# A change to a kernel

A Trainium2 kernel in raw Bass. Each change is traced through the code before it is run; then its result is given, and at the end why.

## The inputs

From the reference program:

~~~python
kernel_name = 'mk_seq_preln_d2_jaxref_r4_ba83b3'
~~~

The reference program's inputs, by name, type and shape:

~~~text
L0_attn_x: float32 [8, 512, 256]
L0_attn_Wq: float32 [256, 256]
L0_attn_Aq: float32 [256, 8]
L0_attn_Bq: float32 [8, 256]
L0_attn_Wk: float32 [256, 256]
L0_attn_Ak: float32 [256, 8]
L0_attn_Bk: float32 [8, 256]
L0_attn_Wv: float32 [256, 256]
L0_attn_Av: float32 [256, 8]
L0_attn_Bv: float32 [8, 256]
L0_attn_Wp: float32 [256, 256]
L0_ffn_gate_w: float32 [8, 256]
L0_ffn_gate_bank: float32 [8, 256, 512]
L0_ffn_up_bank: float32 [8, 256, 512]
L0_ffn_down_bank: float32 [8, 512, 256]
L1_attn_W_in: float32 [3072, 256]
L1_attn_b_in: float32 [3072]
L1_attn_W_out: float32 [256, 1024]
L1_attn_b_out: float32 [256]
L1_ffn_w_gate: float32 [704, 256]
L1_ffn_w_up: float32 [704, 256]
L1_ffn_w_down: float32 [256, 704]
~~~

## The kernel

This version passes the check below. Parts that the changes do not touch are left out, as marked.

~~~python
from contextlib import ExitStack
import math
import numpy as np
import concourse.bass as bass
from concourse import mybir
from concourse.alu_op_type import AluOpType as ALU
ACT = mybir.ActivationFunctionType
AX = mybir.AxisListType
F32, F16, BF16 = mybir.dt.float32, mybir.dt.float16, mybir.dt.bfloat16
I32, U32 = mybir.dt.int32, mybir.dt.uint32
P = 128
B, T, D = 8, 512, 256
N_TOK = B * T
N_TILES = N_TOK // P
QT = T // P
C = D // P
HEADS = 16
GROUP_TILES = ((0, 1), (2,), (3,))
GROUP_COLS = [sum((i + 1) * P for i in g) for g in GROUP_TILES]
GROUPS = len(GROUP_TILES) * HEADS
EPS = 1e-5
NEG = -1.0e30
DH0 = D // HEADS
TERMS0 = 6 * DH0
W0_SCALE = 16.0
K0 = TERMS0 + 6
DH1 = 64
W1_SCALE = 64.0
V_SCALE = 16.0
E, H0 = 8, 512
W_SCALE = 16.0
SLOTS = N_TOK // P + E - 1
RAW_RING = 2
L1_PARTS = (SLOTS - 7) // 2
# ... lines 35 to 42 stand in the diff
DVE_ORDER = ("OMNWL", "OLWMN")
LAG_PH, LAG_PL = 3, 4
class Tally:
    def __init__(self, per):
        self.per, self.n, self.trip = per, 0, None
    def add(self, k=1):
        self.n += k
    def enter(self, trip):
        self.trip, self.mark = trip, self.n
    def leave(self, trips):
        assert self.n - self.mark == self.per, (self.n - self.mark, self.per)
        self.n, self.trip = self.mark + self.per * trips, None
    def value(self, back=0):
        v = self.n - back
        return v if self.trip is None else self.trip * self.per + v
def wait(eng, sem, value):
    if isinstance(value, int) and value <= 0:
        return
    eng.wait_ge(sem, value)
def layernorm_stats(block, stats, s_bn, n_bn, s_st, s_sd):
    mv, sd = stats["mv"], stats["sd"]
    @block.vector
    def _(dve):
        for t in range(N_TILES):
            if n_bn:
                wait(dve, s_bn, n_bn - N_TILES + t + 1)
            dve.bn_aggr(mv[:, t, :], stats["bn"][:, t, :]).then_inc(s_st, 1)
        dve.wait_ge(s_st, N_TILES)
        dve.tensor_scalar(sd[:, :], mv[:, :, 1], EPS, None, ALU.add).then_inc(s_st, 1)
        dve.wait_ge(s_sd, 1)
        dve.reciprocal(stats["rstd"][:, :], sd[:, :]).then_inc(s_sd, 1)
    @block.scalar
    def _(act):
        act.wait_ge(s_st, N_TILES + 1)
        act.activation(sd[:, :], sd[:, :], ACT.Sqrt).then_inc(s_sd, 1)
def attention(block, layer, x_sb, stats, consts, w, sem, sb, banks, aside=None):
    LAG_T, LAG_HI, LAG_LO, LAG_PV, LAG_WA, LAG_WV = LAGS[layer]
    LAG_OUT = LAG_PV + 3
    L1 = layer == 1
    if L1:
        AT_1 = (1, 2, 4, 6, 8, 12, 14, 15, 16, 18, 19, 21)
        AT_XT = (19, 20, 22, 23)
        AT_0 = (24, 26, 28, 30, 33, 34, 36, 38, 39, 40, 42, 43)
        AT_PROJ, YT_LAG = (55, 56, 57, 58), 1
    else:
        AT_1, AT_XT, AT_0 = (4, 8, 11, 14), (20, 22, 25, 26), (29, 32, 35, 38)
        AT_PROJ, YT_LAG = (57, 58, 60, 61), 3
    DH = DH1 if L1 else DH0
    HC = P // DH
    CHUNKS = HEADS // HC
    FILLS = 2 if L1 else 1
    QW = 128 if L1 else K0
    KW = 192 if L1 else K0
    VW = 130 if L1 else 51
    OW = 65 if L1 else 51
    PIECES = 12 if L1 else 4
    S, PT, W, ob = banks[0:2], banks[2:5], banks[5:7], banks[7]
    LOW = F16 if L1 else BF16
    ident_f, ident_b, ident_h, mask = consts["ident_f"], consts["ident_b"], consts["ident_h"], consts["mask"]
    ident_l = ident_h if L1 else ident_b
    q_stage = sb(f"q_stage{layer}", [P, 2, QT, 8, QW], LOW)
    k_stage = sb(f"k_stage{layer}", [P, 2, QT, 8, KW], LOW)
    v_stage = sb(f"v_stage{layer}", [P, 2, QT, 8, VW], LOW)
    stack = sb(f"stack{layer}", [P, 2, (1 + FILLS) * T], LOW)
    xn = sb(f"xn{layer}", [P, 2, D], F32)
    xnT = sb(f"xnT{layer}", [P, 2, C, T] if L1 else [P, C, T], F16 if L1 else F32)
    prob = [sb(f"prob{layer}_{g}", [P, n], F32) for g, n in enumerate(GROUP_COLS)]
    p_hi = [sb(f"p_hi{layer}_{g}", [P, 2, n], F16) for g, n in enumerate(GROUP_COLS)]
    p_lo = [sb(f"p_lo{layer}_{g}", [P, 2, n], F16) for g, n in enumerate(GROUP_COLS)]
    one = sb(f"one{layer}", [P, 1], F32)
    neg_max = sb(f"neg_max{layer}", [P, QT], F32)
    y = sb(f"y{layer}", [P, 2, QT, P], F32)
    yT = sb(f"yT{layer}", [P, CHUNKS, T], F32)
    rsum = sb(f"rsum{layer}", [P, 2 if L1 else 1, QT * (1 if L1 else HC)], F32)
    if L1:
        t_buf = sb("t_buf", [P, 4, 512], F32)
        xn_part = sb("xn_part", [P, 2, 2, D], F16)
        rope_u = sb("rope_u", [P, 2, 8, 64], F32)
        rope_w = sb("rope_w", [P, 8, 64], F32)
        rope_z = sb("rope_z", [P, 2, 8, 64], F32)
# ... lines 123 to 153 left out
    def work(k, last):
        out = []
        nxt = [] if last else [1]
        h, r = divmod(k, 3)
        if 0 <= k < GROUPS and r < FILLS:
            out += [("stack", 0, h + 1, r)] if h + 1 < HEADS else [("stack", 1, 0, r) for _ in nxt]
        out += [("piece", 0, 1, p) for p, at in enumerate(AT_1) if at == k]
        for _ in nxt:
            out += [("xT", 1, j) for j, at in enumerate(AT_XT) if at == k]
            out += [("piece", 1, 0, p) for p, at in enumerate(AT_0) if at == k]
        out += [("yT", 0, c) for c in range(CHUNKS) if k == 3 * (HC * (c + 1) - 1) + LAG_OUT + YT_LAG]
        out += [("proj", 0, i) for i, at in enumerate(AT_PROJ) if at == k]
        return out
    assert AT_PROJ[-1] - GROUPS < 3 * (HC - 1) + LAG_OUT + YT_LAG
    TAIL = AT_PROJ[-1] + 1 + LAG_WV
    FILLS_W = FILLS * HEADS + 2 * PIECES + QT + CHUNKS + QT
    assert FILLS_W % 2 == 0
# ... lines 171 to 183 left out
    def run(eng, prologue, slot, tallies, next_batch=lambda: None, besides=None):
        def batch(b, first, last):
            next_batch()
            for k in range(GROUPS):
                if first and besides:
                    besides(eng, k)
                slot(b, 0, k, last)
                if not first and k + GROUPS < TAIL:
                    slot(b, -1, k + GROUPS, False)
        prologue()
        batch(0, True, False)
        with eng.Fori(1, B - 1) as b:
            for t in tallies:
                t.enter(b - 1)
            batch(b, False, False)
        for t in tallies:
            t.leave(B - 2)
        batch(B - 1, False, True)
        for k in range(GROUPS, TAIL):
            slot(B - 1, 0, k, True)
    @block.tensor
    def _(pe):
        work_banks = Banks()
        def scores(b, h, g):
            G = b * GROUPS + 3 * h + g
# ... lines 209 to 225 left out
        def transpose_probs(b, h, g):
            G = b * GROUPS + 3 * h + g
# ... lines 228 to 233 left out
        def pv(b, h, g):
            G = b * GROUPS + 3 * h + g
            if g == 0:
                wait(pe, s_y if L1 else s_oev, b * HEADS + h)
                if h % 8 == 0:
                    wait(pe, s_piece, (2 * b + h // 8 + 1) * PIECES)
            wait(pe, s_lo, G + 1)
            off = 0
            for i in GROUP_TILES[g]:
                o = ob[:, i * OW:(i + 1) * OW]
                for kt in range(i + 1):
                    hi, lo = p_hi[g][:, h % 2, off:off + P], p_lo[g][:, h % 2, off:off + P]
                    off += P
                    v = v_stage[:, h // 8, kt, h % 8, :]
                    a, z = kt == 0, kt == i
                    if L1:
                        pe.matmul(o, hi, v[:, 0:65], start=a, stop=False)
                        pe.matmul(o, hi, v[:, 65:130], start=False, stop=False)
                        last = pe.matmul(o, lo, v[:, 0:65], start=False, stop=z)
                    else:
                        pe.matmul(o, hi, v[:, 0:51], start=a, stop=False)
                        last = pe.matmul(o[:, 0:34], lo, v[:, 0:34], start=False, stop=z)
            last.then_inc(s_pv, 1)
        taken = [None, None]
        def fill(cur, off, kind, *a):
# ... lines 259 to 288 left out
            elif kind == "piece":
# ... lines 290 to 298 left out
                if L1:
                    terms = [(x, w_, c) for x, w_ in ((0, 0), (0, 1), (1, 0)) for c in range(C)]
                    for k, (x, w_, c) in enumerate(terms):
# ... lines 302 to 308 left out
            elif kind == "yT":
                c, = a
                wait(pe, s_y, (b * HEADS + HC * (c + 1)) if L1 else (b * CHUNKS + c + 1))
                for i in range(QT):
                    last = pe.transpose(out[:, i * P:(i + 1) * P], y[:, c % 2, i, :], ident_f[:, :])
                taken[bank] = (s_yT, CHUNKS, off, c + 1)
            else:
                i, = a
                wait(pe, s_yT, (b + 1) * CHUNKS)
                for c in range(CHUNKS):
                    last = pe.matmul(out[:, 0:D], yT[:, c, i * P:(i + 1) * P], w["out"][:, c, :],
                                     start=c == 0, stop=c == CHUNKS - 1)
# ... lines 321 to 335 left out
        def slot(cur, off, k, last):
            b = cur + off
            for part in PE_ORDER[layer]:
                if part == "S" and k < GROUPS:
                    scores(b, k // 3, k % 3)
                elif part == "T" and 0 <= k - LAG_T < GROUPS:
                    transpose_probs(b, (k - LAG_T) // 3, (k - LAG_T) % 3)
                elif part == "P" and 0 <= k - LAG_PV < GROUPS:
                    pv(b, (k - LAG_PV) // 3, (k - LAG_PV) % 3)
# ... lines 345 to 349 left out
    def _(act):
        work_banks = Banks()
        def exp(b, h, g):
            G = b * GROUPS + 3 * h + g
# ... lines 354 to 361 left out
        def hi(b, h, g):
            G = b * GROUPS + 3 * h + g
# ... lines 364 to 366 left out
        def take(kind, b, *a):
# ... lines 368 to 393 left out
            elif kind == "yT":
                c, = a
                wait(act, s_fill, n)
                act.activation(yT[:, c, :], W[bank][:, :], ACT.Copy).then_inc(s_yT, 1)
# ... lines 398 to 423 left out
        def slot(cur, off, k, last):
            b = cur + off
            for part in ACT_ORDER[layer]:
# ... lines 427 to 429 left out
                elif part == "E" and k < GROUPS:
                    exp(b, k // 3, k % 3)
                elif part == "H" and 0 <= k - LAG_HI < GROUPS:
# ... lines 433 to 438 left out
    def _(dve):
        work_banks = Banks()
        def row_max(b, h, g):
            G = b * GROUPS + 3 * h + g
# ... lines 443 to 449 left out
        def lo(b, h, g):
            G = b * GROUPS + 3 * h + g
# ... lines 452 to 454 left out
        def take_out(b, h):
            wait(dve, s_pv, b * GROUPS + 3 * (h + 1))
            c = h // HC
            if L1:
# ... lines 459 to 461 left out
                wait(dve, s_yT, b * CHUNKS + c - 1)
# ... lines 463 to 465 left out
            else:
# ... lines 467 to 469 left out
                if h % HC == HC - 1:
                    m = b * CHUNKS + c
# ... lines 472 to 541 left out
        def slot(cur, off, k, last):
            b = cur + off
            h, r = divmod(k - LAG_OUT, 3)
            for part in DVE_ORDER[layer]:
                if part == "O" and r == 0 and 0 <= h < HEADS:
                    take_out(b, h)
                elif part == "M" and k < GROUPS:
                    row_max(b, k // 3, k % 3)
                elif part == "N" and k + 1 in AT_XT and not last:
                    normalize(b + 1, AT_XT.index(k + 1))
                elif part == "L" and 0 <= k - LAG_LO < GROUPS:
# ... lines 553 to 558 left out
    def _(pool):
# ... lines 560 to 574 left out
            half, p = a
            m = b * 2 * PIECES + half * PIECES + p
            wait(pool, s_taken, m + 1)
            j = p
            r, q = rest[:, p % 2, :, :], parts[:, p % 2, :, :, :]
            own(first_copy(q[:, :, 1, :], r))
            own(pool.tensor_tensor(q[:, :, 2, :], r, q[:, :, 1, :], ALU.subtract))
            wait(pool, s_st, b * HEADS - HEADS + 8 * half + 8)
            qs = q_stage[:, half, j, :, 0:TERMS0].rearrange("p h (t d) -> p h t d", d=DH0)
            ks = k_stage[:, half, j, :, 0:TERMS0].rearrange("p h (t d) -> p h t d", d=DH0)
            put = first_copy
            for dst, src, n_parts in ((0, 0, 3), (3, 0, 2), (5, 0, 1)):
                put(qs[:, :, dst:dst + n_parts, :], q[:, 0:8, src:src + n_parts, :])
                put = copy
            for dst, part, times in ((0, 0, 3), (3, 1, 2), (5, 2, 1)):
                copy(ks[:, :, dst:dst + times, :], q[:, 8:16, part:part + 1, :].to_broadcast([P, 8, times, DH0]))
            wait(pool, s_pv, 3 * (b * HEADS - HEADS + 8 * half + 8))
            fin = first_copy(v_stage[:, half, j, :, :].rearrange("p h (t d) -> p h t d", d=17)[:, :, :, 0:16],
                             q[:, 16:24, :, :])
            fin.then_inc(s_piece, 1)
        def rotate(b, half, p):
            t, j = piece_parts(p)
            if t == 2:
                return
            m = b * 2 * PIECES + half * PIECES + p
            n = b * 16 + 8 * half + p
            src = t_buf[:, p % 4, :].rearrange("p (h d) -> p h d", d=64)
            sin = w["sin"][:, t, j, :]
            wait(pool, s_taken, m + 1)
            wait(pool, s_z, n)
            pool.tensor_tensor(rope_w[:, :, 0:32], src[:, :, 32:64],
                               sin[:, 0:32].unsqueeze(1).to_broadcast([P, 8, 32]), ALU.mult)
            own(pool.tensor_tensor(rope_w[:, :, 32:64], src[:, :, 0:32],
                                   sin[:, 32:64].unsqueeze(1).to_broadcast([P, 8, 32]), ALU.mult))
            wait(pool, s_u, n + 1)
            wait(pool, s_piece, m - (1 if p >= 2 else 5))
            pool.tensor_tensor(rope_z[:, p % 2, :, :], rope_u[:, p % 2, :, :], rope_w[:, :, :], ALU.add).then_inc(s_z, 1)
        def piece_lo(b, half, p):
            m = b * 2 * PIECES + half * PIECES + p
            t, j = piece_parts(p)
            wait(pool, s_ph, m + 1)
            if t == 2:
                v = v_stage[:, half, j, :, :]
                pool.tensor_tensor(v[:, :, 65:129], t_buf[:, p % 4, :].rearrange("p (h d) -> p h d", d=64), v[:, :, 0:64],
                                   ALU.subtract).then_inc(s_piece, 1)
            else:
                stage = (q_stage, k_stage)[t][:, half, j, :, :]
                pool.tensor_tensor(stage[:, :, 64:128], rope_z[:, p % 2, :, :], stage[:, :, 0:64],
                                   ALU.subtract).then_inc(s_piece, 1)
        def prologue():
            vs = v_stage[:, :, :, :, :]
            pool.memset(one[:, :], 1.0).then_inc(s_one, 1)
            pool.wait_ge(s_one, 1)
            if L1:
                for half in range(2):
                    pool.memset(vs[:, half, :, :, 64:65].rearrange("p t h o -> p (t h) o"), V_SCALE)
                    last = pool.memset(vs[:, half, :, :, 129:130].rearrange("p t h o -> p (t h) o"), 0.0)
            else:
                for half in range(2):
                    v3 = vs[:, half, :, :, :].rearrange("p t h (s d) -> p (t h) s d", d=17)
                    pool.memset(v3[:, :, 0, 16:17], 1.0)
                    pool.memset(v3[:, :, 1:3, 16:17], 0.0)
                    for stage, table in ((q_stage, w["alibi_q"]), (k_stage, w["alibi_k"])):
                        last = copy(stage[:, half, :, :, TERMS0:K0], table[:, :, 8 * half:8 * half + 8, :])
            last.then_inc(s_const, 1)
            for p in range(PIECES):
                if L1:
                    rotate(0, 0, p)
                    piece_lo(0, 0, p)
                else:
                    take("piece", 0, 0, p)
        def slot(cur, off, k, last):
            b = cur + off
            if L1:
                for ahead, half, p in pieces(k - LAG_PL, last):
                    piece_lo(b + ahead, half, p)
                for ahead, half, p in pieces(k - LAG_WV, last):
                    rotate(b + ahead, half, p)
            else:
                for ahead, half, p in pieces(k - LAG_WV, last):
# ... lines 655 to 663 stand in the diff
    VW = 32
    TERMS = [(a, b, c) for a, b in ((0, 0), (0, 1), (1, 0)) for c in range(C)]
    KT_COLS = [(QT - kt) * P for kt in range(QT)]
    T_GROUPS = (((0, 0), (1, 0), (2, 0), (3, 0)), ((1, 1), (2, 1), (3, 1), (3, 3)), ((2, 2), (3, 2)))
    KT_AT = {0: 0, 1: 512, 3: 896, 2: 1024}
    T_AT = (0, 512, 1024, 1280)
    IN_GROUP = {i: (g, sum((j + 1) * P for j in tiles if j < i)) for g, tiles in enumerate(GROUP_TILES) for i in tiles}
    S, PT, W, ob = banks[0:2], banks[2:5], banks[5:7], banks[7]
    ident_f, ident_b, mask = consts["ident_f"], consts["ident_b"], consts["mask"]
    q_stage = sb("q_stage0", [P, 2, QT, 8, K0], BF16)
    k_stage = sb("k_stage0", [P, 2, QT, 8, K0], BF16)
    v_stage = sb("v_stage0", [P, 2, QT, 8, VW], F32)
    stack = sb("stack0", [P, 2, 2 * T], BF16)
    xn = sb("xn0", [P, 2, D], F32)
    xnT = sb("xnT0", [P, 2, C, T], F16)
    prob = [sb(f"prob0_{g}", [P, 2, n], F32) for g, n in enumerate(GROUP_COLS)]
    probT = sb("probT0", [P, 2, 4, T_AT[3]], F32)
    one = sb("one0", [P, 1], F32)
    neg_max = sb("neg_max0", [P, QT], F32)
    oT = sb("oT0", [P, T], F32)
    y = sb("y0", [P, 2, QT, P], F32)
    yT = sb("yT0", [P, 2, CHUNKS, T], F16)
    rsum = sb("rsum0", [P, QT * 4], F32)
    parts = sb("parts", [P, 2, 16, 3, DH], BF16)
    rest = sb("rest", [P, 2, 16, DH], F32)
    s_scores = sem("scores_ready")
    s_max = sem("max_ready")
    s_exp = sem("probs_ready")
    s_pt = sem("probs_transposed")
    s_pta = sem("probsT_first_taken")
    s_ptv = sem("probsT_rest_taken")
    s_pv = sem("quad_pv_ready")
    s_oT = sem("quad_outT_taken")
    s_st = sem("stack_filled")
    s_stev = [sem("stack_even_ready"), sem("stack_odd_ready")]
    s_fill = sem("work_filled")
    s_taken = sem("piece_taken")
    s_v = sem("values_ready")
    s_xn = sem("xn_ready")
    s_piece = sem("piece_staged")
    s_ph = sem("piece_hi_ready")
    s_pool = sem("pool_step")
    s_y = sem("quad_y_ready")
    s_rs = sem("row_sums_inverted")
    s_xnTh = sem("xnT_high_ready")
    s_xnT = sem("xnT_ready")
    s_yTh = sem("yT_high_ready")
    s_yT = sem("yT_ready")
    s_proj = sem("x_updated")
    s_const = sem("stages_prepared")
    s_one = sem("one_ready")
    def work(k, last):
        out = []
        nxt = [] if last else [1]
        h, r = divmod(k, 3)
        if 0 <= k < GROUPS and r == 0:
            out += [("stack", 0, h + 1)] if h + 1 < HEADS else [("stack", 1, 0) for _ in nxt]
        out += [("piece", 0, 1, p) for p, at_ in enumerate(AT_1) if at_ == k]
        out += [("values", 0, j) for j, at_ in enumerate(AT_V) if at_ == k]
        for _ in nxt:
# ... lines 724 to 733 stand in the diff
    class Banks:
        def __init__(self):
            self.bank = 0
            self.t = Tally(FILLS_W - HEADS)
        def next(self, kind):
            self.bank = 1 - self.bank
            if kind != "stack":
                self.t.add()
            return self.bank, self.t.value()
    def run(eng, prologue, slot, tallies, next_batch=lambda: None):
        def batch(b, first, last):
            next_batch()
            for k in range(GROUPS):
                slot(b, 0, k, last)
                if not first and k + GROUPS < TAIL:
                    slot(b, -1, k + GROUPS, False)
        prologue()
        batch(0, True, False)
        with eng.Fori(1, B - 1) as b:
            for t in tallies:
                t.enter(b - 1)
            batch(b, False, False)
        for t in tallies:
            t.leave(B - 2)
        batch(B - 1, False, True)
        for k in range(GROUPS, TAIL):
            slot(B - 1, 0, k, True)
    @block.tensor
    def _(pe):
        work_banks = Banks()
        def scores(b, h, g):
            G = b * GROUPS + 3 * h + g
            if g == 0:
                wait(pe, s_stev[h % 2], b * (HEADS // 2) + h // 2 + 1)
            wait(pe, s_exp, G - 1)
            off = 0
            for i in GROUP_TILES[g]:
                L = (i + 1) * P
                out = S[(3 * h + g) % 2][:, off:off + L]
                pe.matmul(out, stack[0:K0, h % 2, i * P:(i + 1) * P], stack[0:K0, h % 2, T:T + L], start=True, stop=False)
                last = pe.matmul(out[:, L - P:L], ident_b[:, :], mask[:, :], start=False, stop=True)
                off += L
            last.then_inc(s_scores, 1)
        def transpose_probs(b, h, r):
            H = b * HEADS + h
            if r == 0:
                wait(pe, s_exp, 3 * (H + 1))
                wait(pe, s_pta, H)
            else:
                wait(pe, s_ptv, 2 * H - 2 + r)
            for n, (i, kt) in enumerate(T_GROUPS[r]):
                g, off = IN_GROUP[i]
                last = pe.transpose(PT[r][:, n * P:(n + 1) * P],
                                    prob[g][:, h % 2, off + kt * P:off + (kt + 1) * P], ident_f[:, :])
            last.then_inc(s_pt, 1)
        def pv(b, c, part):
# ... lines 790 to 804 stand in the diff
            b = cur + off
            bank, _ = work_banks.next(kind)
            if taken[bank]:
                s, per, ago, c = taken[bank]
                wait(pe, s, (cur + ago) * per + c)
            out = W[bank][:, :]
            if kind == "stack":
                h, = a
                if h % 8 == 0:
                    wait(pe, s_piece, (2 * b + h // 8 + 1) * PIECES)
                for stage, col in ((q_stage, 0), (k_stage, T)):
                    for j in range(QT):
                        last = pe.transpose(out.bitcast(BF16)[0:K0, col + j * P:col + (j + 1) * P],
                                            stage[:, h // 8, j, h % 8, :], ident_b[:, :])
                last.then_inc(s_st, 1)
                taken[bank] = (s_stev[h % 2], HEADS // 2, off, h // 2 + 1)
                return
            if kind == "xT":
                j, = a
                wait(pe, s_xn, b * QT + j + 1)
                for c in range(C):
                    last = pe.transpose(out[:, c * P:(c + 1) * P], xn[:, j % 2, c * P:(c + 1) * P], ident_f[:, :])
                taken[bank] = (s_xnT, QT, off, j + 1)
            elif kind == "piece":
                half, j = a
                wait(pe, s_xnT, b * QT + j + 1)
                for n, (x_, w_, c) in enumerate(TERMS):
                    last = pe.matmul(out[:, 0:256], xnT[:, x_, c, j * P:(j + 1) * P],
                                     w["in"][:, w_, c, half * 384:half * 384 + 256],
                                     start=n == 0, stop=n == len(TERMS) - 1)
                taken[bank] = (s_taken, 2 * PIECES, off, half * PIECES + j + 1)
            elif kind == "values":
                j, = a
                for n, (x_, w_, c) in enumerate(TERMS):
                    last = pe.matmul(out[:, 0:256].rearrange("p (f n) -> p f n", f=2), xnT[:, x_, c, j * P:(j + 1) * P],
                                     w["in"][:, w_, c, :].rearrange("p (f n) -> p f n", f=2)[:, :, 256:384],
                                     start=n == 0, stop=n == len(TERMS) - 1)
                taken[bank] = (s_v, QT, off, j + 1)
            elif kind == "oT":
                c, = a
                wait(pe, s_oT, b * QUADS + c + 1)
                for i in range(QT):
                    last = pe.transpose(out[:, i * P:(i + 1) * P], oT[:, i * P:(i + 1) * P], ident_f[:, :])
                taken[bank] = (s_y, QUADS, off, c + 1)
            elif kind == "yT":
                c, = a
                wait(pe, s_y, b * QUADS + 2 * c + 2)
                for i in range(QT):
                    last = pe.transpose(out[:, i * P:(i + 1) * P], y[:, c % 2, i, :], ident_f[:, :])
                taken[bank] = (s_yT, CHUNKS, off, c + 1)
            else:
                i, = a
                wait(pe, s_yT, (b + 1) * CHUNKS)
                for n, (y_, w_, c) in enumerate(TERMS):
                    last = pe.matmul(out[:, 0:D], yT[:, y_, c, i * P:(i + 1) * P], w["out"][:, w_, c, :],
                                     start=n == 0, stop=n == len(TERMS) - 1)
                taken[bank] = (s_proj, QT, off, i + 1)
            last.then_inc(s_fill, 1)
        def next_batch():
            for bank in range(2):
                if taken[bank]:
                    s, per, ago, c = taken[bank]
                    taken[bank] = (s, per, ago - 1, c)
        def prologue():
            pe.wait_ge(s_const, 1)
            for j in range(QT):
                fill(0, 0, "xT", j)
            for p in range(PIECES):
                fill(0, 0, "piece", 0, p)
            fill(0, 0, "stack", 0)
        def slot(cur, off, k, last):
            b = cur + off
            if k < GROUPS:
                scores(b, k // 3, k % 3)
            if 0 <= k - LAG_T < GROUPS:
# ... lines 880 to 888 stand in the diff
        work_banks = Banks()
        def exp(b, h, g):
            wait(act, s_max, b * GROUPS + 3 * h + g + 1)
            if g == 0:
                wait(act, s_pt, 3 * (b * HEADS + h - 1))
            off = 0
            for i in GROUP_TILES[g]:
                L = (i + 1) * P
                last = act.activation(prob[g][:, h % 2, off:off + L], S[(3 * h + g) % 2][:, off:off + L], ACT.Exp, bias=neg_max[:, i:i + 1])
                off += L
            last.then_inc(s_exp, 1)
        def take_probs(b, h):
            H = b * HEADS + h
            wait(act, s_pt, 3 * H + 1)
            wait(act, s_pv, b * QUADS + h // 4 - 1)
            act.activation(probT[:, (h // 4) % 2, h % 4, T_AT[0]:T_AT[1]], PT[0][:, :], ACT.Copy).then_inc(s_pta, 1)
        def take_out(b, c):
            Q = b * QUADS + c
            wait(act, s_pv, Q + 1)
            wait(act, s_y, Q)
            act.activation(oT[:, :], ob[:, :], ACT.Copy).then_inc(s_oT, 1)
        def take(kind, b, *a):
            bank, n = work_banks.next(kind)
            if kind == "stack":
                h, = a
                if h % 2 == 0:
                    wait(act, s_st, b * HEADS + h + 1)
                    wait(act, s_scores, 3 * (b * HEADS + h - 1))
                    act.activation(stack[0:K0, 0, :], W[bank][:, :].bitcast(BF16)[0:K0, :], ACT.Copy).then_inc(s_stev[0], 1)
            elif kind == "xT":
                j, = a
                wait(act, s_fill, n)
                act.activation(xnT[:, 0, :, j * P:(j + 1) * P],
                               W[bank][:, 0:D].rearrange("p (c n) -> p c n", c=C), ACT.Copy).then_inc(s_xnTh, 1)
            elif kind == "piece":
                half, p = a
                m = b * 8 + half * 4 + p
                wait(act, s_fill, n)
                wait(act, s_piece, m - 1)
                act.activation(parts[:, p % 2, :, 0, :],
                               W[bank][:, 0:256].rearrange("p (h d) -> p h d", d=DH), ACT.Copy,
                               scale=1.0 / W0_SCALE).then_inc(s_ph, 1)
            elif kind == "values":
                j, = a
                wait(act, s_fill, n)
                wait(act, s_pv, b * QUADS)
                act.activation(v_stage[:, :, j, :, 0:DH], W[bank][:, 0:256].rearrange("p (f h d) -> p f h d", f=2, d=DH),
                               ACT.Copy, scale=1.0 / W0_SCALE).then_inc(s_v, 1)
            elif kind == "yT":
                c, = a
                wait(act, s_fill, n)
                act.activation(yT[:, 0, c, :], W[bank][:, :], ACT.Copy).then_inc(s_yTh, 1)
        def prologue():
            for j in range(QT):
                take("xT", 0, j)
            for p in range(PIECES):
                take("piece", 0, 0, p)
            take("stack", 0, 0)
        def slot(cur, off, k, last):
            b = cur + off
            h, r = divmod(k - LAG_T - LAG_EV, 3)
            if r == 0 and 0 <= h < HEADS:
# ... lines 951 to 957 stand in the diff
                take(kind, b + ahead, *a)
        run(act, prologue, slot, [work_banks.t])
    @block.vector
    def _(dve):
        work_banks = Banks()
        def row_max(b, h, g):
            G = b * GROUPS + 3 * h + g
            wait(dve, s_scores, G + 1)
            off = 0
            for i in GROUP_TILES[g]:
                L = (i + 1) * P
                last = dve.tensor_reduce(neg_max[:, i:i + 1], S[(3 * h + g) % 2][:, off:off + L], AX.X, ALU.max, negate=True)
                off += L
            last.then_inc(s_max, 1)
        def take_probs(b, h, r):
            H = b * HEADS + h
            wait(dve, s_pt, 3 * H + r + 1)
            wait(dve, s_pv, b * QUADS + h // 4 - 1)
            dve.tensor_copy(probT[:, (h // 4) % 2, h % 4, T_AT[r]:T_AT[r + 1]],
                            PT[r][:, 0:T_AT[r + 1] - T_AT[r]]).then_inc(s_ptv, 1)
        def take(kind, b, *a):
            bank, n = work_banks.next(kind)
            if kind == "stack":
                h, = a
                if h % 2:
                    wait(dve, s_st, b * HEADS + h + 1)
                    wait(dve, s_scores, 3 * (b * HEADS + h - 1))
                    dve.tensor_copy(stack[0:K0, 1, :], W[bank][:, :].bitcast(BF16)[0:K0, :]).then_inc(s_stev[1], 1)
            elif kind == "piece":
                half, p = a
                m = b * 2 * PIECES + half * PIECES + p
                wait(dve, s_fill, n)
                wait(dve, s_piece, m - 1)
                dve.wait_ge(s_ph, m + 1)
                dve.scalar_tensor_tensor(out=rest[:, p % 2, :, :], in0=W[bank][:, 0:256].rearrange("p (h d) -> p h d", d=DH),
                                         scalar=1.0 / W0_SCALE, in1=parts[:, p % 2, :, 0, :],
                                         op0=ALU.mult, op1=ALU.subtract).then_inc(s_taken, 1)
            elif kind == "xT":
                j, = a
                wait(dve, s_xnTh, b * QT + j + 1)
                dve.tensor_tensor(xnT[:, 1, :, j * P:(j + 1) * P], W[bank][:, 0:D].rearrange("p (c n) -> p c n", c=C),
                                  xnT[:, 0, :, j * P:(j + 1) * P], ALU.subtract).then_inc(s_xnT, 1)
            elif kind == "yT":
                c, = a
                wait(dve, s_yTh, b * CHUNKS + c + 1)
                dve.tensor_tensor(yT[:, 1, c, :], W[bank][:, :], yT[:, 0, c, :], ALU.subtract).then_inc(s_yT, 1)
            elif kind == "oT":
                c, = a
                Q = b * QUADS + c
                o = W[bank][:, :].rearrange("p (i j d) -> p i j d", j=4, d=VW)
                wait(dve, s_fill, n)
                dve.reciprocal(rsum[:, :].rearrange("p (i j) -> p i j", j=4), o[:, :, :, DH]).then_inc(s_rs, 1)
                wait(dve, s_rs, Q + 1)
                wait(dve, s_yT, b * CHUNKS + c // 2 - 1)
                half = (c % 2) * 4 * DH
                dve.tensor_tensor(y[:, (c // 2) % 2, :, half:half + 4 * DH].rearrange("p i (j d) -> p i j d", d=DH),
                                  o[:, :, :, 0:DH],
                                  rsum[:, :].rearrange("p (i j) -> p i j", j=4).unsqueeze(3).to_broadcast([P, QT, 4, DH]),
                                  ALU.mult).then_inc(s_y, 1)
            elif kind == "proj":
                i, = a
                tile = b * QT + i
                wait(dve, s_fill, n)
                x_tile = x_sb[:, bass.ds(tile, 1), :].rearrange("p o d -> p (o d)")
                dve.scalar_tensor_tensor(out=x_tile, in0=W[bank][:, 0:D], scalar=1.0 / W0_SCALE, in1=x_tile,
                                         op0=ALU.mult, op1=ALU.add).then_inc(s_proj, 1)
                wait(dve, s_proj, tile + 1)
                dve.bn_stats(stats["bn"][:, bass.ds(tile, 1), :].rearrange("p o d -> p (o d)"),
                             x_sb[:, bass.ds(tile, 1), :].rearrange("p o d -> p (o d)"))
        def normalize(b, j):
            tile = b * QT + j
            wait(dve, s_xnT, tile - 1)
            dve.tensor_scalar(xn[:, j % 2, :], x_sb[:, bass.ds(tile, 1), :].rearrange("p o d -> p (o d)"),
                              stats["mv"][:, bass.ds(tile, 1), 0], stats["rstd"][:, bass.ds(tile, 1)],
                              ALU.subtract, ALU.mult).then_inc(s_xn, 1)
        def prologue():
            for j in range(QT):
                normalize(0, j)
                take("xT", 0, j)
            for p in range(PIECES):
                take("piece", 0, 0, p)
            take("stack", 0, 0)
        def slot(cur, off, k, last):
            b = cur + off
            if k < GROUPS:
                row_max(b, k // 3, k % 3)
            if k + 1 in AT_XT and not last:
                normalize(b + 1, AT_XT.index(k + 1))
            for kind, ahead, *a in work(k - LAG_WV, last):
                take(kind, b + ahead, *a)
            h, r = divmod(k - LAG_T - LAG_EV, 3)
# ... lines 1049 to 1131 left out
def l1_attention(nc, x_sb, stats, consts, pos, ys, l1, raw_scope, sem, psb, scope):
# ... lines 1133 to 1138 left out
    s_sum = [sem(f"results_added{b}") for b in range(B)]
# ... lines 1140 to 1194 left out
    def act_aside(act, k):
        if k == 16:
            roots(act, GROUP_B)
        if k == GROUPS - 1:
            roots(act, GROUP_C)
    def dve_aside(dve, k):
# ... lines 1201 to 1207 left out
        if k == GROUPS - 2:
            variances(dve, GROUP_C)
        if k == GROUPS - 1:
# ... lines 1211 to 1242 left out
def moe_route(nc, d, x_sb, stats, ident_f, sem, sb, s_ln, xs, raw, w_gu, w_dn, pos, tile_expert, banks):
# ... lines 1244 to 1277 left out
    assert GU_LEN == 2 * DN_LEN
# ... lines 1279 to 1286 left out
    after = range(ALONG, E * W_PIECES)
    with nc.Block() as block:
# ... lines 1289 to 1299 left out
        def _(dve):
            def weights_low(k):
                (raw_, lo), (_, hi) = cut(*divmod(k, W_PIECES), 1), cut(*divmod(k, W_PIECES), 0)
# ... lines 1303 to 1398 left out
        def _(act):
            def weights_high(k):
                e, q = divmod(k, W_PIECES)
# ... lines 1402 to 1425 left out
def moe_experts(nc, d, l1, ident_h, sem, sb, xs, ys, w_gu, w_dn, tile_expert, banks):
    HC = H0 // P
# ... lines 1428 to 1449 left out
    assert TAIL - HEAD == 2 * L1_PARTS and HEAD == 6
    def run(eng, step):
        for s in range(-1, HEAD):
            step(s, s % 2, s // 2)
        with eng.Fori(0, (TAIL - HEAD) // 2) as i:
# ... lines 1455 to 1460 left out
    with nc.Block() as block:
        @block.sync
        def _(sp):
# ... lines 1464 to 1476 left out
            with sp.Fori(0, (TAIL - HEAD) // 2) as i:
# ... lines 1478 to 1485 left out
        def _(pe):
            def products(banks_, n, x, w, e):
                terms = [(a, b, c) for a, b in ((0, 0), (0, 1), (1, 0)) for c in range(n)]
                for k, (a, b, c) in enumerate(terms):
# ... lines 1490 to 1585 left out
def fp4_ffn(nc, d, x_sb, stats, consts, sem, tensors, s_ln, out_view):
# ... lines 1587 to 1591 left out
    with ExitStack() as scope:
# ... lines 1593 to 1600 left out
        with ExitStack() as inner, nc.Block() as block:
# ... lines 1602 to 1640 left out
            def _(dve):
# ... lines 1642 to 1652 left out
                for n_m, (m, width) in enumerate(MATRICES):
# ... lines 1654 to 1669 left out
            def _(pe):
                for u, (m, i, k) in enumerate(units):
# ... lines 1672 to 1690 left out
            def _(act):
# ... lines 1692 to 1695 left out
                for u, (m, i, k) in enumerate(units):
# ... lines 1697 to 1711 left out
            def _(pool):
                for n_m, (m, width) in enumerate(MATRICES):
# ... lines 1714 to 1753 left out
        assert (TAIL - HEAD) % 2 == 0
        def run(eng, step):
            for s in range(-AHEAD, HEAD):
                step(s, s % 2)
            with eng.Fori(0, (TAIL - HEAD) // 2) as i:
# ... lines 1759 to 1768 left out
        with nc.Block() as block:
            @block.tensor
            def _(pe):
                PASSES = ((0, 0), (0, 1), (1, 0))
                def step(s, r):
# ... lines 1774 to 1788 left out
                    if on(s):
                        wait(pe, s_xl, s + 1)
                        for j, (n0, n1) in enumerate(PIECES):
                            wait(pe, s_h, s * NP - NP + j + 1)
                            terms = [(a, b, c) for a, b in PASSES for c in range(C)]
                            for k, (a, b, c) in enumerate(terms):
# ... lines 1795 to 1807 left out
            def _(act):
                def step(s, r):
# ... lines 1810 to 1820 left out
                    if on(s):
                        for j, (n0, n1) in enumerate(PIECES):
# ... lines 1823 to 1909 left out
            def _(sp):
                with sp.Fori(0, N_TILES) as t:
# ... lines 1912 to 1914 left out
def build(nc, d, out):
    with ExitStack() as ctx:
# ... lines 1917 to 1928 left out
        s_x = [sem(f"x_loaded{b}") for b in range(B)]
# ... lines 1930 to 1940 left out
        with ExitStack() as scope:
# ... lines 1942 to 1953 left out
            with nc.Block() as block:
# ... lines 1955 to 1962 left out
                def _(sp):
                    for b in range(B):
# ... lines 1965 to 1989 left out
                def _(dve):
# ... lines 1991 to 2001 left out
                    for n, (raw_, parts_) in enumerate(((w_out_raw, w_out), (w_raw, w_in))):
# ... lines 2003 to 2011 left out
            with nc.Block() as block:
                attention0(block, x_sb, stats, consts, {"in": w_in, "out": w_out, "alibi_q": al_q, "alibi_k": al_k},
                           lambda n: sem(n + "_a0"), psb, banks, LAGS0, AT0)
# ... lines 2015 to 2057 left out
def kernel(L0_attn_x, L0_attn_Wq, L0_attn_Aq, L0_attn_Bq, L0_attn_Wk, L0_attn_Ak, L0_attn_Bk, L0_attn_Wv, L0_attn_Av,
# ... lines 2059 to 2077 left out
    out = nc.dram_tensor("out", (B, T, D), F32, kind="ExternalOutput").ap()
    build(nc, d, out)
    return run_bass_kernel_spmd(nc, [arrays], core_ids=[0]).results[0]["out"]
~~~

## The check

Each version is built for the chip and then run in the instruction-level simulator with its race detector on. The run must end, and the outputs must be finite and agree with the reference within bounds. A version can fail by a data race, a semaphore race, a deadlock, NaN or inf, wrong values, a read of memory that it has not written, or a refusal by the build. The simulator fills memory that was never written with NaN and refuses most reads of bytes that still belong to an earlier tile.

## Change 1, to the kernel above

~~~diff
--- before.py
+++ after.py
@@ -35,8 +35,8 @@
 GU_LEN, DN_LEN = 2 * D // P * H0, H0 // P * D
 H1 = 704
 FP4_BLOCK = 16
-LAGS0 = (4, 1, 14)
-AT0 = ((1, 4, 7, 10), (13, 16, 19, 22), (23, 24, 26, 27), (31, 34, 37, 40), 26, 29, (68, 73, 76, 77))
+LAGS0 = (4, 1)
+AT0 = ((1, 4, 7, 10), (13, 16, 19, 22), (24, 27, 30, 33), (31, 34, 37, 40), (17, 20, 23), 24, 26, (63, 66), (73, 76, 91, 94))
 LAGS = ((2, 2, 3, 4, 0, 1), (2, 2, 3, 4, 0, 1))
 PE_ORDER = ("STFP", "STPF")
 ACT_ORDER = ("HEW", "PHWE")
@@ -655,9 +655,10 @@
                     take("piece", b + ahead, half, p)
         run(pool, prologue, slot, [chain], besides=aside and aside[2])
 def attention0(block, x_sb, stats, consts, w, sem, sb, banks, lags, at):
-    LAG_T, LAG_EV, LAG_PV = lags
+    LAG_T, LAG_EV = lags
     LAG_WA, LAG_WV = 0, 1
-    AT_1, AT_V, AT_XT, AT_0, AT_OT, AT_YT, AT_PROJ = at
+    AT_1, AT_V, AT_XT, AT_0, AT_PV, AT_OUT, AT_OT, AT_YT, AT_PROJ = at
+    PV_KT = ((0,), (1,), (2, 3))
     DH, HC = DH0, 8
     CHUNKS, QUADS = HEADS // HC, HEADS // 4
     PIECES = 4
@@ -724,10 +725,10 @@
             out += [("xT", 1, j) for j, at_ in enumerate(AT_XT) if at_ == k]
             out += [("piece", 1, 0, p) for p, at_ in enumerate(AT_0) if at_ == k]
         out += [("oT", 0, c) for c in range(QUADS) if k == 12 * c + AT_OT]
-        out += [("yT", 0, c) for c in range(CHUNKS) if k == 24 * c + 12 + AT_YT]
+        out += [("yT", 0, c) for c, at_ in enumerate(AT_YT) if at_ == k]
         out += [("proj", 0, i) for i, at_ in enumerate(AT_PROJ) if at_ == k]
         return out
-    assert AT_PROJ[-1] - GROUPS < 12 + AT_YT
+    assert AT_PROJ[-1] - GROUPS < AT_YT[0]
     TAIL = AT_PROJ[-1] + 1 + LAG_WV
     FILLS_W = HEADS + 2 * PIECES + QT + QT + QUADS + CHUNKS + QT
     assert FILLS_W % 2 == 0
@@ -790,15 +791,16 @@
             Q = b * QUADS + c
             if part == 0:
                 wait(pe, s_oT, Q)
-                wait(pe, s_v, (b + 1) * QT)
                 wait(pe, s_pta, 4 * (Q + 1))
-                wait(pe, s_ptv, 8 * (Q + 1))
-            for kt in ((0, 3), (1, 2))[part]:
+            else:
+                wait(pe, s_ptv, 8 * Q + 6 + part)
+            wait(pe, s_v, b * QT + PV_KT[part][-1] + 1)
+            for kt in PV_KT[part]:
                 for j in range(4):
                     last = pe.matmul(ob[32 * j:32 * j + VW, kt * P:T], v_stage[:, c // 2, kt, 4 * (c % 2) + j, :],
                                      probT[:, c % 2, j, KT_AT[kt]:KT_AT[kt] + KT_COLS[kt]],
-                                     start=kt == 0, stop=kt == 2, tile_position=(0, 32 * j))
-            if part == 1:
+                                     start=kt == 0, stop=kt == QT - 1, tile_position=(0, 32 * j))
+            if part == 2:
                 last.then_inc(s_pv, 1)
         taken = [None, None]
         def fill(cur, off, kind, *a):
@@ -880,9 +882,10 @@
                 transpose_probs(b, (k - LAG_T) // 3, (k - LAG_T) % 3)
             for kind, ahead, *a in work(k, last):
                 fill(cur, off + ahead, kind, *a)
-            c, part = divmod(k - 9 - LAG_PV, 12)
-            if 0 <= c < QUADS and part < 2:
-                pv(b, c, part)
+            for part, at_ in enumerate(AT_PV):
+                c, r = divmod(k - at_, 12)
+                if r == 0 and 0 <= c < QUADS:
+                    pv(b, c, part)
         run(pe, prologue, slot, [work_banks.t], next_batch)
     @block.scalar
     def _(act):
@@ -951,7 +954,7 @@
                 take_probs(b, h)
             if k < GROUPS:
                 exp(b, k // 3, k % 3)
-            c, r = divmod(k - 11 - LAG_PV, 12)
+            c, r = divmod(k - AT_OUT, 12)
             if r == 0 and 0 <= c < QUADS:
                 take_out(b, c)
             for kind, ahead, *a in work(k - LAG_WA, last):
~~~

### Trace

1. The hunks in order.
- Constants: `LAGS0` loses `LAG_PV`. `AT_XT` moves from (23, 24, 26, 27) to (24, 27, 30, 33). New values: `AT_PV` = (17, 20, 23), `AT_OUT` = 24, `AT_OT` = 26, `AT_YT` = (63, 66), `AT_PROJ` = (73, 76, 91, 94).
- Unpacking, and `PV_KT = ((0,), (1,), (2, 3))`.
- `work`: yT chunk c at `AT_YT[c]` (before: 41 and 65). New assert, new `TAIL`. Touches `y`, `yT`, W banks, `s_y`, `s_yT`, `s_fill`.
- `pv`: three parts, new waits on `s_ptv` and `s_v`, order kt 0, 1, 2, 3, `s_pv` after part 2. Touches `ob`, `probT`, `v_stage`.
- PE `slot`: part p of quad c at k = 12c + `AT_PV[p]`.
- ACT `slot`: `take_out` at 12c + 24.

2. Build checks. Nine names, nine entries in `AT0`. The assert gives 94 − 48 = 46 < 63. `TAIL` = 96, so tail slots 48..95 pair with k = 0..47 of the next batch. The last DVE take, `work(k - LAG_WV)` at 95, reaches 94. `FILLS_W` = 16+8+4+4+4+2+4 = 42, even, and each fill still occurs once per batch. No buffer shape changes.

3. Which `probT` columns does each part read? T group 0 holds kt 0 (columns 0:512, ACT, `s_pta`). Group 1 holds kt 1 at 512:896 and tile (3,3) at 896:1024. Group 2 holds kt 2 at 1024:1280. DVE gives two `s_ptv` increments per head. For Q = 0, part 1 waits for 7, which is r = 1 of head 3, and part 2 waits for 8, which is r = 2 of head 3. Part 0 waits `s_pta` ≥ 4. For Q = 5 the values are 47, 48 and 24. Each read is covered, given that the DVE call at lines 1049 onward, left out, takes r = 1, 2.

4. Are these waits met in slot order? Head 3 is transposed at PE slots 13, 14, 15. ACT takes it at k − 5 = 9, slot 14; DVE at 15 and 16. Part 0 runs at 17. Values fill at 13, 16, 19, 22 and ACT takes them in the same slot. Part 0 (17) needs `s_v` ≥ 4b+1, part 1 (20) needs 4b+2, part 2 (23) needs 4b+4. All producers lie in earlier slots.

5. Accumulation in `ob`. The kt 0 matmul has `start=True` and writes columns 0:512 on quadrant j. The Trainium skill, "PSUM — Partial Sum Buffer", states that the first matmul clears the bits of the bank on the quadrants it writes, and that groups in different quadrants of one bank are independent. Later kt add onto kt·128:512. Other matmuls in between target S, PT and W. `take_out` waits `s_pv` ≥ Q+1, and part 0 of the next quad (slot 29) waits `s_oT` ≥ Q from ACT slot 24. Reads and writes of `ob` alternate.

6. Overwrites of PV inputs. `take_probs` of head 8 (slot 29) waits `s_pv` ≥ 4b+1, produced at 23. Values of batch b+1 (ACT slot 13) wait `s_pv` ≥ 4(b+1). Quad 3 part 2 sits at 59, paired with k = 11, so it comes first and the wait is met.

7. `oT` and its fill. ACT `take_out` runs at 24, 36, 48, 60 and waits `s_y` ≥ Q, produced by DVE at 27, 39, 51, 63. PE fills oT at 26, 38, 50, 62. For c = 0 of b+1 (slot 24), `s_y` ≥ 4b+4 came at tail slot 63 (k = 15). No cycle here.

8. `y` slots. DVE writes `y[:, (c // 2) % 2]` after `s_yT` ≥ 2b + c//2 − 1. For b = 1, c = 0 (slot 27) that is 1: chunk 0 of batch 0, taken at tail 64 (k = 16), so slot 0 is free. For c = 2 (slot 51) it is 2: chunk 1 of batch 0, taken at 67. PE yT at 63 waits `s_y` ≥ 4b+2 and at 66 waits 4b+4 (DVE 63). Both met.

9. Is `yT` overwritten while a projection reads it? Projections of batch b run at 73, 76, 91, 94, i.e. k = 25, 28, 43, 46 of batch b+1. ACT writes `yT[:, 0, 0]` of b+1 at its slot 63, after `wait(act, s_fill, n)`. That fill follows the projections on PE, and the Trainium skill, "PSUM — Partial Sum Buffer", says matmuls complete in program order. The DVE write waits `s_yTh`. This closes on the `s_fill` wait.

10. Bank tracking across the loop. All engines walk `work` with the same arguments, but DVE lags by one slot, so the merged order must agree. PE order per slot is work(k), then work(k+48). DVE sees work(k−1), work(k+47). At DVE slot 0 that is work(−1) (empty) and work(47), empty since 47 mod 3 = 2 and no entry equals 47. Then work(0), work(48), both orders alike; work(48) is empty. PE ends a batch with work(47), work(95), DVE with work(46), work(94). The sequences match.

11. Static state inside `Fori`. The body is traced once with `taken` left by batch 0, which has no tail. Batch 0's last two fills are stack(7) at 42 and stack of next head 0 at 45 (k = 42 gives h = 14, head 15). In a steady batch the end order is stack 42, proj 91 (k = 43), stack 45, proj 94 (k = 46). So the last two fills are stack 45 and proj 94. Which bank? Batch 0 lacks the tail fills: oT 50, 62, yT 63, 66 and four projections, eight fills, so parity holds. Prologue 9 fills start at bank 1, ending on bank 1. Batch 0 has 34 fills, ending with stack 45 on bank 1, head 15 on bank 0. A steady batch has 42 fills and also ends on bank 1, now with proj 94; stack 45 lands on bank 0.

12. First fills of the body. Slot 0 fills stack head 1 into bank 0, waiting on the traced `taken[0]` = (`s_stev[1]`, 8, −1, 8): head 15 of b−1. From trip b = 2 bank 0 really holds the stack of head 0 of batch b. Its ACT read is covered, because `scores` at slot 0 waits `s_stev[0]` ≥ 8b+1 before the fill.

13. Slot 1 fills piece (half 1, p 0) into bank 1, waiting on the traced `taken[1]` = (`s_stev[0]`, 8, 0, 1). From b = 2 bank 1 holds proj 3 of batch b−2, read by DVE at its slot 47 (tail 95), with `s_proj`. No `s_proj` wait is emitted. Does another wait order it? DVE order: `row_max`(47), tail take proj 94, then `row_max`(b, 0). PE `scores` at slot 1 waits `s_exp` ≥ G−1 = 48b, the exp of group 47 of b−1, which needs only `row_max`(47), issued before the proj take. `transpose_probs` is not reached at k = 1; tail slot 48 transposes group 44 (h 14, r 2), waiting `s_ptv` ≥ 2H, from DVE slot 48 = head 14's... 2H counts head 13, r = 2 (slot 46), also earlier. The piece waits `s_xnT`, from slot 34. The stack fill waits `s_piece` only for h % 8 = 0. Nothing follows the DVE read.

14. Before the change the projections ended at 77 (k = 29), so steady batches ended on the two stacks, matching the traced state. Now the piece matmuls of b = 2 write `W[1][:, 0:256]` unordered against the DVE read of `W[bank][:, 0:D]`. No deadlock or build refusal precedes it. The forecast is a data race on PSUM bank W[1], at slot 1 of trip b = 2.

Verdict before the run: it fails with a data race (chance of passing: 8 in 100).

### Result

The version failed with a data race.

~~~text
PsumBankConflict: PSUM bank conflict (core 0): PE WRITE(a0_bank6) and the earlier DVE READ(a0_bank6) both use PSUM bank 6, partitions 0-31, and nothing orders them: the earlier instruction is DVE instruction #345 and engine PE is only synchronized with DVE instructions through #344.
Prior Instruction I-5197 : DVE TensorScalarPtr out=[dt.float32@x_sb_sb_set:R[DVE_tmp_5195][[8192, 128], [1, 256]]] in=[dt.float32@a0_bank6_set:[[512, 128], [1, 256]], 0.0625, dt.float32@x_sb_sb_set:R[DVE_tmp_5195][[8192, 128], [1, 256]]] op0=AluOpType.mult reverse0=False op1=AluOpType.add reverse1=False apply_transpose=False is_tensor_scalar_addr=False is_scalar_tensor_tensor=True is_tensor_tensor_scan=False negate_second_output=False  update:S[x_updated_a0]++1
Current Instruction I-1080 :  PE Matmult wait:S[xnT_ready_a0]>=R[PE_tmp_1077] out=[dt.float32@a0_bank6_set:[[512, 128], [1, 256]]] in=[dt.float16@w_in0_sb_set+384:[[3072, 128], [1, 256]], dt.float16@xnT0_sb_set:[[2048, 128], [1, 128]]] start_tensor_calc=True stop_tensor_calc=False tile_size=(128, 128) tile_position=(0, 0) 
~~~

## Trying a fix

Steps 11 to 14 found this fault. DVE #345, the projection read of `a0_bank6` (`W[1]`), has PE synchronized only through #344; I-1080 is the piece matmul waiting on `xnT_ready_a0`. `AT_PROJ` must end at or before 89, so that stacks 42 and 45 close every batch, as traced.

~~~diff
--- before.py
+++ after.py
@@ -37,5 +37,5 @@
 FP4_BLOCK = 16
 LAGS0 = (4, 1)
-AT0 = ((1, 4, 7, 10), (13, 16, 19, 22), (24, 27, 30, 33), (31, 34, 37, 40), (17, 20, 23), 24, 26, (63, 66), (73, 76, 91, 94))
+AT0 = ((1, 4, 7, 10), (13, 16, 19, 22), (24, 27, 30, 33), (31, 34, 37, 40), (17, 20, 23), 24, 26, (63, 66), (73, 76, 83, 89))
 LAGS = ((2, 2, 3, 4, 0, 1), (2, 2, 3, 4, 0, 1))
 PE_ORDER = ("STFP", "STPF")
~~~

The last projections now fill at k = 35 and 41 of the next batch, before stacks 42 and 45. Stack 45 waits on `s_proj` in its own bank, so the traced `taken` entries name the true occupants in every trip. `FILLS_W` stays 42 and parity is unchanged; `TAIL` becomes 91. The new neighbours, pieces at 34, 37 and 40, have producers in earlier slots. A fault in the reordered PV accumulation could still have been hidden. Chance of passing: 88 in 100.

The patched version passed the check.

The pass confirms that the bank's reader is now ordered; it was not run on a chip. The patch cures the fault: stacks 42 and 45 close every batch. It gives up the late slots of the last two projections, from 91 and 94 to 83 and 89. "must end at or before 89" holds for that state only: with an end at 90, row maximum 46 already orders the read. Setting `taken[1]` to the `s_proj` entry before the body was another place.

## Why change 1 failed

The rule comes from the code: `taken[bank]` is Python state, so the body of `eng.Fori(1, B - 1)` is traced once with what batch 0 left, and batch 0 runs no tail slots. Before the change the projections ended at 77 (k = 29), so every batch ended on two stacks and the traced entries held.

A chip is exposed too (not run): the Trainium skill, "PSUM — Partial Sum Buffer", says overlapping accesses by two engines to one bank and quadrant raise a collision and mostly give the reader wrong data.

The trace in hindsight. Steps 11 and 13 decided it: the stale `taken[1]` and the pair of `proj` read and piece matmul match the message. The counts 9, 34, 42 and 8 recount correctly, and the patched version keeps them.

False words:
- Step 1 lists "`AT_OT` = 26" under "New values"; it was 26 before.
- Step 11, "stack(7) at 42": the fill is head 15, as its own parenthesis says.
- Step 13, "`s_xnT`, from slot 34": piece 0 waits for 4b+1, given at VectorE slot 25 of the batch before.

Steps 3, 4 and 13 rested on the left-out VectorE `take_probs` call likely taking r = 1, 2.

To carry over. When a change moves, adds or removes a fill in a kernel whose `Fori` body is traced once with Python-side bank state, list the last user of each bank after the peeled batch and after a steady batch. If they differ, the first fills of the body wait on the wrong semaphore or count from the second trip on, and they are ordered only if that wait or some other wait also covers the true last user.
